# A change to a kernel

A Trainium2 kernel in Tile for eight cores. Each change is traced through the code before it is run; then its result is given, and at the end why.

## The inputs

From the reference program:

~~~python
kernel_name = 'mk_sandwich_d2_jaxref_r8_893c63'
~~~

The reference program's inputs, by name, type and shape, before any split over the cores:

~~~text
L0_attn_x: bfloat16 [4, 512, 256]
L0_attn_A_log: bfloat16 [256, 16]
L0_attn_D: bfloat16 [256]
L0_attn_W_xproj: bfloat16 [96, 256]
L0_attn_W_dt: bfloat16 [256, 64]
L0_attn_b_dt: bfloat16 [256]
L0_ffn_gamma: bfloat16 [256]
L0_ffn_beta: bfloat16 [256]
L0_ffn_weight: bfloat16 [256, 256]
L0_ffn_bias: bfloat16 [256]
L0_ffn_alpha: bfloat16 [256]
L1_attn_W_delta: bfloat16 [256, 128]
L1_attn_W_dt: bfloat16 [128, 256]
L1_attn_b_dt: bfloat16 [256]
L1_attn_W_B: bfloat16 [256, 16]
L1_attn_W_C: bfloat16 [256, 16]
L1_attn_A_log: bfloat16 [256, 16]
L1_attn_D: bfloat16 [256]
L1_ffn_gate_w: bfloat16 [16, 256]
L1_ffn_w1: bfloat16 [16, 176, 256]
L1_ffn_w2: bfloat16 [16, 256, 176]
L1_ffn_w3: bfloat16 [16, 176, 256]
L1_ffn_sw1: bfloat16 [352, 256]
L1_ffn_sw2: bfloat16 [256, 352]
L1_ffn_sw3: bfloat16 [352, 256]
~~~

## The kernel

This version passes the check below.

~~~python
from concourse import mybir
from concourse import replica_groups as rg
from concourse.masks import make_identity
F32 = mybir.dt.float32
BF = mybir.dt.bfloat16
HF = mybir.dt.float16
AF = mybir.ActivationFunctionType
ALU = mybir.AluOpType
ET = mybir.EngineType
EPS = 1e-5
NG = 8
SEG = 130
def input_shard_spec():
    return {}
def kernel(tc, ins, outs):
    nc = tc.nc
    V, S, P, T = nc.vector, nc.scalar, nc.gpsimd, nc.tensor
    out = outs[0]
    with (
        tc.sbuf_pool(name="const", bufs=1) as cst,
        tc.sbuf_pool(name="work", bufs=2) as wk,
        tc.psum_pool(name="big", bufs=2) as pbig,
        tc.psum_pool(name="misc", bufs=2) as pmisc,
        tc.psum_pool(name="acc", bufs=2) as pacc,
        tc.manual_schedule(),
    ):
        st_in = [[cst.tile([128, 32], HF, name=f"sti{l}{c}") for c in range(2)] for l in range(2)]
        st_out = [[cst.tile([128, 32], HF, name=f"sto{l}{c}") for c in range(2)] for l in range(2)]
        og = cst.tile([128, 8, 2, 256], BF, name="og")
        WG = [cst.tile([128, 8, 768], BF, name=f"wg{s}") for s in range(3)]
        shared = [st_in[l][c][:] for l in range(2) for c in range(2)] + [og[:]] + [w[:] for w in WG]
        xs2 = cst.tile([128, 2, 256], BF, name="xs2")
        xs = [xs2[:, c, :] for c in range(2)]
        w1n = cst.tile([128, 3, 256], BF, name="w1n")
        w3n = cst.tile([128, 3, 256], BF, name="w3n")
        w2n = cst.tile([128, 2, 384], BF, name="w2n")
        def arms(engines):
            for arm in tc.SwitchCoreId(engines, n=128):
                yield arm.logical, arm.logical % 8, arm.node_id_4
        S.preload_act_table_set("natural_log_exp_and_others")
        x_in = ins["L0_attn_x"]
        for _, r, _n in arms([ET.SP]):
            b, q = r // 2, r % 2
            nc.sync.dma_start(
                out=xs2[:], in_=x_in[b].rearrange("(c q p) d -> q p c d", c=2, q=2)[q]
            )
        def load(shape, src, name, dt=BF):
            t = cst.tile(shape, dt, name=name)
            nc.sync.dma_start(out=t[:], in_=src)
            return t
        def brow(src, name):
            return load([128, 256], src[:].unsqueeze(0).broadcast_to([128, 256]), name)
        wx = load([96, 256], ins["L0_attn_W_xproj"][:, :], "wx")
        wdt0 = load([128, 2, 64], ins["L0_attn_W_dt"][:, :].rearrange("(k p) r -> p k r", p=128), "wdt0")
        al0 = load([128, 2, 16], ins["L0_attn_A_log"][:, :].rearrange("(k p) n -> p k n", p=128), "al0")
        bd0 = load([1, 256], ins["L0_attn_b_dt"][:].unsqueeze(0), "bd0")
        al1 = load([128, 2, 16], ins["L1_attn_A_log"][:, :].rearrange("(k p) n -> p k n", p=128), "al1")
        D0 = brow(ins["L0_attn_D"], "D0")
        fw = load([128, 2, 256], ins["L0_ffn_weight"][:, :].rearrange("(k p) i -> p k i", p=128), "fw")
        gbr = cst.tile([4, 128], BF, name="gbr")
        nc.sync.dma_start(out=gbr[0:2, :], in_=ins["L0_ffn_gamma"][:].rearrange("(k p) -> k p", p=128))
        nc.sync.dma_start(out=gbr[2:4, :], in_=ins["L0_ffn_beta"][:].rearrange("(k p) -> k p", p=128))
        fbias = load([1, 256], ins["L0_ffn_bias"][:].unsqueeze(0), "fbias")
        alpha = brow(ins["L0_ffn_alpha"], "alpha")
        w1f = ins["L1_ffn_w1"][:, :, :].rearrange("e i d -> (e i) d")
        w3f = ins["L1_ffn_w3"][:, :, :].rearrange("e i d -> (e i) d")
        w2, sw1, sw2, sw3 = ins["L1_ffn_w2"], ins["L1_ffn_sw1"], ins["L1_ffn_sw2"], ins["L1_ffn_sw3"]
        for _, r, _n in arms([ET.SP]):
            j0 = r * 384
            nr = min(384, 2816 - j0)
            ns = nr // 128
            nc.sync.dma_start(out=w1n[:, 0:ns, :], in_=w1f[j0:j0 + nr, :].rearrange("(s p) d -> p s d", p=128))
            nc.sync.dma_start(out=w3n[:, 0:ns, :], in_=w3f[j0:j0 + nr, :].rearrange("(s p) d -> p s d", p=128))
            j = j0
            while j < j0 + nr:
                e = j // 176
                je = min((e + 1) * 176, j0 + nr)
                nc.sync.dma_start(
                    out=w2n[:, :, j - j0:je - j0],
                    in_=w2[e, :, j - e * 176:je - e * 176].rearrange("(k p) i -> p k i", p=128),
                )
                j = je
            if ns < 3:
                ms = (3 - ns) * 128
                nc.sync.dma_start(out=w1n[:, ns:3, :], in_=sw1[0:ms, :].rearrange("(s p) d -> p s d", p=128))
                nc.sync.dma_start(out=w3n[:, ns:3, :], in_=sw3[0:ms, :].rearrange("(s p) d -> p s d", p=128))
                nc.sync.dma_start(out=w2n[:, :, nr:384], in_=sw2[:, 0:ms].rearrange("(k p) i -> p k i", p=128))
        wdel = load([128, 2, 128], ins["L1_attn_W_delta"][:, :].rearrange("(k p) r -> p k r", p=128), "wdel")
        wdt1 = load([128, 256], ins["L1_attn_W_dt"][:, :], "wdt1")
        bd1 = load([1, 256], ins["L1_attn_b_dt"][:].unsqueeze(0), "bd1")
        wbc = cst.tile([128, 2, 32], BF, name="wbc")
        nc.sync.dma_start(out=wbc[:, :, 0:16], in_=ins["L1_attn_W_B"][:, :].rearrange("(k p) n -> p k n", p=128))
        nc.sync.dma_start(out=wbc[:, :, 16:32], in_=ins["L1_attn_W_C"][:, :].rearrange("(k p) n -> p k n", p=128))
        D1 = brow(ins["L1_attn_D"], "D1")
        gw = load([16, 256], ins["L1_ffn_gate_w"][:, :], "gw")
        s1n = load([96, 256], sw1[256:352, :], "s1n")
        s3n = load([96, 256], sw3[256:352, :], "s3n")
        s2n = load([128, 2, 96], sw2[:, 256:352].rearrange("(k p) i -> p k i", p=128), "s2n")
        idf = cst.tile([128, 128], F32, name="idf")
        idh = cst.tile([128, 128], HF, name="idh")
        idb = cst.tile([128, 128], BF, name="idb")
        epst = cst.tile([128, 2], F32, name="epst")
        P.memset(epst[:, 0:1], EPS)
        P.memset(epst[:, 1:2], EPS * EPS)
        make_identity(nc, idb[:])
        P.tensor_copy(idh[:], idb[:])
        P.tensor_copy(idf[:], idb[:])
        ones = cst.tile([1, 128], BF, name="ones")
        P.memset(ones[:], 1.0)
        zrow = cst.tile([1, 256], BF, name="zrow")
        P.memset(zrow[:], 0.0)
        NAA = 5
        aas = [cst.tile([128, NG, SEG], F32, name=f"aa{i}") for i in range(NAA)]
        bbs = [cst.tile([128, NG, SEG], HF, name=f"bb{i}") for i in range(NAA)]
        for i in range(NAA):
            P.memset(aas[i][:, :, 0:2], 0.0)
            P.memset(bbs[i][:, :, 0:1], 0.0)
        for l in range(2):
            for c in range(2):
                P.memset(st_in[l][c][:], 0.0)
        def mps(shape, dt=F32):
            return pmisc.tile(shape, dt, name="mps")
        with tc.collective(replica_groups=[list(range(8))], shared_outs=shared, sems=20) as cc:
            sst = {}
            si = 0
            for l in range(2):
                for c in range(2):
                    for g in range(4):
                        sst[l, c, g] = cc.sems[si]
                        si += 1
            s_out = cc.sems[si:si + 2]
            s_w = cc.sems[si + 2]
            for _, r, _n in arms([ET.Pool]):
                for l in range(2):
                    for c in range(2):
                        for g4 in range(4):
                            if r % 2 == 1 or c == 1:
                                cc.wait_inc(sst[l, c, g4], 16, acquire=[st_in[l][c][:, g4 * 8:(g4 + 1) * 8]])
            selE = cst.tile([16, 16, 176], HF, name="selE")
            def rstd_of(var_ap, scale=1.0, eps=0):
                r = wk.tile([128, 1], F32, name="rstd", bufs=8)
                S.activation(r[:], var_ap, AF.Ln, bias=epst[:, eps:eps + 1], scale=scale)
                S.activation(r[:], r[:], AF.Exp, scale=-0.5)
                return r
            def stats(src):
                st = wk.tile([128, 6], F32, name="st", bufs=8)
                mv = wk.tile([128, 2], F32, name="mv", bufs=8)
                V.bn_stats(st[:], src)
                V.bn_aggr(mv[:], st[:])
                return mv
            def transposed(src16, name):
                ps = mps([128, 2, 128], HF)
                for k in range(2):
                    T.transpose(ps[:, k, :], src16[:, k * 128:(k + 1) * 128], idh[:])
                xT = wk.tile([128, 2, 128], HF, name=name, bufs=4)
                S.copy(xT[:], ps[:])
                return xT
            def neg_exp(al, name):
                a = cst.tile([128, 32], F32, name=name)
                S.activation(a[:], al[:].rearrange("p k n -> p (k n)"), AF.Exp)
                return a
            dg = [cst.tile([128, 32, 128], HF, name=f"dg{l}") for l in range(2)]
            wxT = cst.tile([128, 2, 96], BF, name="wxT")
            wdT0 = cst.tile([64, 256], BF, name="wdT0")
            pres = {}
            def attn_pre(l, c, x):
                first = l == 0 and c == 0
                mv = stats(x)
                rs = rstd_of(mv[:, 1:2])
                yield
                xh = wk.tile([128, 256], HF, name="xh")
                V.tensor_scalar(xh[:], x, mv[:, 0:1], rs[:], ALU.subtract, ALU.mult)
                xT = transposed(xh, "xT")
                yield
                xn = wk.tile([128, 256], F32, name="xn")
                V.tensor_scalar(xn[:], x, mv[:, 0:1], rs[:], ALU.subtract, ALU.mult)
                dx = wk.tile([128, 256], F32, name="dx")
                V.tensor_tensor(dx[:], xn[:], (D0, D1)[l][:], ALU.mult)
                if l == 0:
                    ps = mps([96, 128])
                    for k in range(2):
                        T.matmul(ps[:], wxT[:, k, :], xT[:, k, :], start=(k == 0), stop=(k == 1))
                    pj = wk.tile([96, 128], HF, name="pj")
                    S.copy(pj[:], ps[:])
                    dtp, bc, base = pj[0:64, :], pj[64:96, :], 64
                else:
                    ps = mps([128, 128])
                    for k in range(2):
                        T.matmul(ps[:], wdel[:, k, :], xT[:, k, :], start=(k == 0), stop=(k == 1))
                    dpt = wk.tile([128, 128], HF, name="dpt")
                    S.copy(dpt[:], ps[:])
                    ps2 = mps([32, 128])
                    for k in range(2):
                        T.matmul(ps2[:], wbc[:, k, :], xT[:, k, :], start=(k == 0), stop=(k == 1))
                    bct = wk.tile([32, 128], HF, name="bct")
                    S.copy(bct[:], ps2[:])
                    dtp, bc, base = dpt[:], bct[:], 0
                yield
                wdT = wdT0 if l == 0 else wdt1
                bd = bd0 if l == 0 else bd1
                ps = mps([128, 2, 128])
                for k in range(2):
                    T.matmul(ps[:, k, :], wdT[:, k * 128:(k + 1) * 128], dtp, start=True, stop=False)
                    T.matmul(ps[:, k, :], bd[:, k * 128:(k + 1) * 128], ones[:], start=False, stop=True)
                e = wk.tile([128, 2, 128], F32, name="sp")
                S.activation(e[:], ps[:], AF.Abs)
                S.activation(e[:], e[:], AF.Exp, scale=-1.0)
                S.activation(e[:], e[:], AF.Ln, bias=1.0)
                yield
                BC = [wk.tile([128, 16, 128], HF, name=f"bc{i}") for i in range(2)]
                def bcast(i, g, eng):
                    pb = pbig.tile([128, NG, 128], F32, name="pb")
                    for n in range(NG):
                        row = base + i * 16 + g * NG + n
                        T.matmul(
                            pb[:, n, :], idh[base:base + 32, row:row + 1].broadcast_to([32, 128]), bc,
                            start=True, stop=True,
                        )
                    (V.tensor_copy if eng is V else S.copy)(BC[i][:, g * NG:(g + 1) * NG, :], pb[:])
                if first:
                    bcast(0, 0, V)
                dt = wk.tile([128, 2, 128], HF, name="dt")
                V.scalar_tensor_tensor(dt[:], ps[:], 0.0, e[:], ALU.max, ALU.add)
                u = wk.tile([128, 2, 128], HF, name="u")
                V.tensor_tensor(u[:], dt[:], xT[:], ALU.mult)
                pres[l, c] = p = dict(dx=dx, dt=dt, u=u, B=BC[0], C=BC[1])
                if not first:
                    bcast(0, 0, S)
                p["ready"] = 1
                yield
                bcast(0, 1, S)
                p["ready"] = 4
                yield
                bcast(1, 0, S)
                yield
                bcast(1, 1, S)
                p["c"] = True
            aab, bbb = [None] * 16, [None] * 16
            yps = {}
            STG = [(0, 0), (0, 1), (1, 0), (1, 1)]
            def can_prep(i):
                p = pres.get(STG[i // 4])
                return p is not None and p.get("ready", 0) > min(i % 2, 1)
            def prep(i):
                l, c = STG[i // 4]
                p = pres[l, c]
                k, g = divmod(i % 4, 2)
                aa, bb = aas[i % NAA], bbs[i % NAA]
                pd = pbig.tile([128, NG, 128], F32, name="pb")
                for n in range(NG):
                    T.matmul(pd[:, n, :], dg[l][:, (i % 4) * NG + n, :], p["dt"][:, k, :], start=True, stop=True)
                S.activation(aa[:, :, 2:SEG], pd[:], AF.Exp)
                (V if i < 2 else P).tensor_tensor(
                    bb[:, :, 2:SEG],
                    p["u"][:, k, :].unsqueeze(1).broadcast_to([128, NG, 128]),
                    p["B"][:, g * NG:(g + 1) * NG, :],
                    ALU.mult,
                )
            def scan(i):
                l, c = STG[i // 4]
                g4 = i % 4
                aa, bb = aas[i % NAA], bbs[i % NAA]
                if g4 == 0:
                    yps[l, c] = yp = pacc.tile([128, 256], F32, name="yp")
                    T.matmul(yp[:], zrow[:, 0:128], zrow[:], start=True, stop=False, skip_group_check=True)
                V.tensor_copy(bb[:, :, 1:2], st_in[l][c][:, g4 * 8:(g4 + 1) * 8].unsqueeze(2))
                hh = wk.tile([128, NG, SEG], HF, name="hh")
                V.tensor_tensor_scan(
                    hh[:].rearrange("p n t -> p (n t)"),
                    aa[:].rearrange("p n t -> p (n t)"),
                    bb[:].rearrange("p n t -> p (n t)"),
                    0.0, ALU.mult, ALU.add,
                )
                so = st_out[l][c]
                V.tensor_copy(so[:, g4 * 8:(g4 + 1) * 8].unsqueeze(2), hh[:, :, SEG - 1:SEG])
                for lg, r, node in arms([ET.Pool]):
                    dc = c if r % 2 == 0 else 1
                    if r % 2 == 0 or c == 0:
                        pi = rg.get_cc_xor_peer_info(lg, 1, node_id_4=node)
                        cc.remote_dma(
                            st_in[l][dc][:, g4 * 8:(g4 + 1) * 8], so[:, g4 * 8:(g4 + 1) * 8],
                            remote_sem=sst[l, dc, g4], pid=pi.peer_pid,
                            routing_id=pi.peer_routing_id, dma_engine_mask=pi.peer_dma_mask,
                        )
                return hh
            def readout(i, hh):
                l, c = STG[i // 4]
                k, g = divmod(i % 4, 2)
                yp = yps[l, c]
                hc = wk.tile([128, NG, 128], HF, name="hc")
                V.tensor_tensor(hc[:], hh[:, :, 2:SEG], pres[l, c]["C"][:, g * NG:(g + 1) * NG, :], ALU.mult)
                for n in range(NG):
                    T.matmul(
                        yp[:, k * 128:(k + 1) * 128], hc[:, n, :], idh[:], start=False,
                        stop=(i % 4 == 3 and n == NG - 1), skip_group_check=True,
                    )
            def yout(l, c):
                y = wk.tile([128, 256], F32, name="y")
                V.tensor_tensor(y[:], yps[l, c][:], pres[l, c]["dx"][:], ALU.add)
                return y
            def residual(x, y_ap, name, res, outap=None):
                mv = stats(y_ap)
                rs = rstd_of(mv[:, 1:2])
                yield
                t = wk.tile([128, 256], F32, name="rt")
                V.tensor_scalar(t[:], y_ap, mv[:, 0:1], rs[:], ALU.subtract, ALU.mult)
                if outap is None:
                    xo = wk.tile([128, 256], F32, name=name)
                    V.tensor_tensor(xo[:], t[:], x, ALU.add)
                    res[name] = xo[:]
                else:
                    V.tensor_tensor(outap, t[:], x, ALU.add)
            X = {}
            def ffn(c):
                y = yout(0, c)
                yield from residual(xs[c], y[:], f"x1_{c}", X)
                x = X[f"x1_{c}"]
                mv = stats(x)
                rs = rstd_of(mv[:, 1:2], scale=1.0 + EPS, eps=1)
                yield
                z = wk.tile([128, 256], F32, name="z")
                V.tensor_scalar(z[:], x, mv[:, 0:1], rs[:], ALU.subtract, ALU.mult)
                ps = mps([128, 2, 128])
                for k in range(2):
                    T.transpose(ps[:, k, :], z[:, k * 128:(k + 1) * 128], idf[:])
                aT = wk.tile([128, 2, 128], BF, name="aT")
                for k in range(2):
                    S.activation(aT[:, k, :], ps[:, k, :], AF.Sign, scale=gbf[:, k:k + 1], bias=gbf[:, 2 + k:3 + k])
                yield
                fp = mps([128, 256])
                T.matmul(fp[:], aT[:, 0, :], fwT[:, 0, :], start=True, stop=False)
                T.matmul(fp[:], aT[:, 1, :], fwT[:, 1, :], start=False, stop=False)
                T.matmul(fp[:], ones[:], fbias[:], start=False, stop=True)
                f = wk.tile([128, 256], F32, name="f")
                V.tensor_tensor(f[:], fp[:], alpha[:], ALU.mult)
                yield from residual(x, f[:], f"x2_{c}", X)
                yield from attn_pre(1, c, X[f"x2_{c}"])
            def moe(c):
                last = c == 1
                y = yout(1, c)
                yield from residual(X[f"x2_{c}"], y[:], f"x3_{c}", X)
                x = X[f"x3_{c}"]
                mv = stats(x)
                rs = rstd_of(mv[:, 1:2])
                yield
                xh = wk.tile([128, 256], HF, name="xh")
                V.tensor_scalar(xh[:], x, mv[:, 0:1], rs[:], ALU.subtract, ALU.mult)
                xT = transposed(xh, "xT")
                yield
                gp = mps([128, 16])
                for k in range(2):
                    T.matmul(gp[:], xT[:, k, :], gwT[:, k, :], start=(k == 0), stop=(k == 1))
                order = [r * 3 + s for s in range(3) for r in range(8)] + [24]
                groups = [order[i:i + 4] for i in range(0, 25, 4)]
                acc = pacc.tile([128, 256], F32, name="yp")
                wr = wk.tile([128, 24, 128], BF, name="wr")
                pend = {}
                def up(gi):
                    gr = groups[gi]
                    nb = len(gr)
                    R = 96 if gr[0] == 24 else 128
                    pab = pbig.tile([128, 2, 4, 128], F32, name="pb")
                    for i, j in enumerate(gr):
                        for m in range(2):
                            for k in range(2):
                                if j < 24:
                                    o = m * 256 + k * 128
                                    lh = WG[j % 3][:, j // 3, o:o + 128]
                                else:
                                    lh = sT[:, m, k, :]
                                T.matmul(pab[0:R, m, i, :], lh, xT[:, k, :], start=(k == 0), stop=(k == 1))
                    sl = wk.tile([128, 4, 128], BF, name="sl")
                    S.activation(sl[0:R, 0:nb, :], pab[0:R, 0, 0:nb, :], AF.Silu)
                    hp = wk.tile([128, 4, 128], BF, name="hp")
                    V.tensor_tensor(hp[0:R, 0:nb, :], sl[0:R, 0:nb, :], pab[0:R, 1, 0:nb, :], ALU.mult)
                    pend[gi] = hp
                nd = [0]
                def down(gi):
                    gr = groups[gi]
                    hp = pend.pop(gi)
                    nr = sum(j < 22 for j in gr)
                    src = hp
                    if nr:
                        hw = wk.tile([128, 4, 128], BF, name="hw")
                        (V if last else P).tensor_tensor(
                            hw[:, 0:nr, :], hp[:, 0:nr, :], wr[:, gi * 4:gi * 4 + nr, :], ALU.mult
                        )
                    for i, j in enumerate(gr):
                        if j < 24:
                            src = hw if j < 22 else hp
                            lh, rh = src[:, i, :], WG[j % 3][:, j // 3, 512:768]
                        else:
                            lh, rh = hp[0:96, i, :], s2T[:]
                        T.matmul(acc[:], lh, rh, start=(nd[0] == 0), stop=(nd[0] == 24))
                        nd[0] += 1
                m8 = wk.tile([128, 8], F32, name="m8")
                V.max(m8[:], gp[:])
                nm = wk.tile([128, 1], F32, name="nm")
                V.tensor_scalar(nm[:], m8[:, 0:1], -1.0, None, ALU.mult)
                ex = wk.tile([128, 16], F32, name="ex")
                sm = wk.tile([128, 1], F32, name="sm")
                S.activation(ex[:], gp[:], AF.Exp, bias=nm[:], accum_out=sm[:])
                S.preload_act_table_set("silu_and_others")
                up(0)
                yield
                V.reciprocal(sm[:], sm[:])
                mk = wk.tile([128, 16], F32, name="mk")
                V.tensor_scalar(mk[:], gp[:], m8[:, 1:2], sm[:], ALU.is_ge, ALU.mult)
                w = wk.tile([128, 16], HF, name="w")
                V.tensor_tensor(w[:], ex[:], mk[:], ALU.mult)
                ps = mps([16, 128], HF)
                T.transpose(ps[:], w[:], idh[:])
                wT = wk.tile([16, 128], HF, name="wT")
                S.copy(wT[:], ps[:])
                up(1)
                yield
                sE = selE[:].rearrange("e a b -> e (a b)")
                for j0 in range(0, 24, 8):
                    pw = pbig.tile([128, 8, 128], F32, name="pb")
                    js = [j for j in order[j0:j0 + 8] if j < 22]
                    for i, j in enumerate(js):
                        T.matmul(pw[:, i, :], sE[:, j * 128:(j + 1) * 128], wT[:], start=True, stop=True)
                    S.copy(wr[:, j0:j0 + len(js), :], pw[:, 0:len(js), :])
                    gi = j0 // 4
                    down(gi)
                    yield
                    up(gi + 2)
                    yield
                    down(gi + 1)
                    if gi + 3 < 7:
                        up(gi + 3)
                    yield
                S.preload_act_table_set("natural_log_exp_and_others")
                down(6)
                yield
                yield from residual(x, acc[:], None, X, outap=og[:, 0, c, :])
                for lg, r, node in arms([ET.Pool]):
                    if r:
                        pi = rg.get_cc_xor_peer_info(lg, r, node_id_4=node)
                        cc.remote_dma(
                            og[:, r, c, :], og[:, 0, c, :], remote_sem=s_out[c], pid=pi.peer_pid,
                            routing_id=pi.peer_routing_id, dma_engine_mask=pi.peer_dma_mask,
                        )
                    else:
                        tot = sum(
                            bin(rg.get_cc_xor_peer_info(lg ^ o, o, node_id_4=node).peer_dma_mask).count("1")
                            for o in range(1, 8)
                        )
                        cc.wait_inc(s_out[c], tot, acquire=[og[:, 1:8, c, :]])
                ov = out[:, :, :].rearrange("b (c q p) d -> c q p b d", c=2, q=2)
                iv = og[:].rearrange("p (b q) c d -> c q p b d", q=2)
                for _lg, r, _node in arms([ET.SP]):
                    if r == 0:
                        for q in range(2):
                            nc.sync.dma_start(out=ov[c, q], in_=iv[c, q])
            gbf = cst.tile([128, 4], F32, name="gbf")
            fwT = cst.tile([128, 2, 256], BF, name="fwT")
            gwT = cst.tile([128, 2, 16], BF, name="gwT")
            sT = cst.tile([128, 2, 2, 96], BF, name="sT")
            s2T = cst.tile([96, 256], BF, name="s2T")
            wmy = [cst.tile([128, 768], BF, name=f"wmy{s}") for s in range(3)]
            def ffn_weights():
                ps = mps([128, 4], BF)
                T.transpose(ps[:], gbr[:], idb[0:4, 0:4])
                V.tensor_copy(gbf[:], ps[:])
                sgs = []
                for k in range(2):
                    mv = stats(fw[:, k, :])
                    nmu = wk.tile([128, 1], F32, name="nmu")
                    V.tensor_scalar(nmu[:], mv[:, 0:1], -1.0, None, ALU.mult)
                    sg = wk.tile([128, 256], BF, name="sg")
                    S.activation(sg[:], fw[:, k, :], AF.Sign, bias=nmu[:])
                    sgs.append(sg)
                yield
                for k in range(2):
                    ps = mps([128, 2, 128], BF)
                    for i in range(2):
                        T.transpose(ps[:, i, :], sgs[k][:, i * 128:(i + 1) * 128], idb[:])
                    S.copy(fwT[:, :, k * 128:(k + 1) * 128], ps[:])
                    yield
            wtot = [0]
            def moe_weights(s):
                ps = mps([128, 768], BF)
                for k in range(2):
                    T.transpose(ps[:, k * 128:(k + 1) * 128], w1n[:, s, k * 128:(k + 1) * 128], idb[:])
                    T.transpose(ps[:, 256 + k * 128:256 + (k + 1) * 128], w3n[:, s, k * 128:(k + 1) * 128], idb[:])
                    T.transpose(ps[:, 512 + k * 128:512 + (k + 1) * 128], w2n[:, k, s * 128:(s + 1) * 128], idb[:])
                S.copy(wmy[s][:], ps[:])
            def moe_send(s):
                wtot[0] += cc.remote_dma_broadcast_einops(
                    WG[s][:], wmy[s][:], remote_sem=s_w, repeat="R p f -> S p R f"
                )
                if s == 2:
                    cc.wait_inc(s_w, wtot[0], acquire=[w[:] for w in WG])
            def shared_weights():
                ps = mps([128, 2, 16], BF)
                for k in range(2):
                    T.transpose(ps[:, k, :], gw[:, k * 128:(k + 1) * 128], idb[0:16, 0:16])
                S.copy(gwT[:], ps[:])
                yield
                ps = mps([128, 2, 2, 96], BF)
                for m, sn in enumerate((s1n, s3n)):
                    for k in range(2):
                        T.transpose(ps[:, m, k, :], sn[:, k * 128:(k + 1) * 128], idb[0:96, 0:96])
                S.copy(sT[:], ps[:])
                yield
                ps = mps([96, 256], BF)
                for k in range(2):
                    T.transpose(ps[:, k * 128:(k + 1) * 128], s2n[:, k, :], idb[:])
                S.copy(s2T[:], ps[:])
            ps = mps([128, 2, 96], BF)
            for k in range(2):
                T.transpose(ps[:, k, :], wx[:, k * 128:(k + 1) * 128], idb[0:96, 0:96])
            p0 = attn_pre(0, 0, xs[0])
            next(p0)
            V.tensor_copy(wxT[:], ps[:])
            ps = mps([64, 256], BF)
            for k in range(2):
                T.transpose(ps[:, k * 128:(k + 1) * 128], wdt0[:, k, :], idb[:])
            next(p0)
            V.tensor_copy(wdT0[:], ps[:])
            A0 = neg_exp(al0, "A0")
            def dgs(g):
                for i in range(g * 8, g * 8 + 8):
                    V.tensor_scalar(dg[0][:, i, :], idh[:], A0[:, i:i + 1], -1.0, ALU.mult, ALU.mult)
            next(p0)
            dgs(0)
            next(p0)
            next(p0)
            prep(0)
            A1 = neg_exp(al1, "A1")
            P.tensor_scalar(A1[:], A1[:], -1.0, 1.0, ALU.mult, ALU.mult)
            P.tensor_tensor(
                dg[1][:],
                idh[:].unsqueeze(1).broadcast_to([128, 32, 128]),
                A1[:].unsqueeze(2).broadcast_to([128, 32, 128]),
                ALU.mult,
            )
            next(p0)
            dgs(1)
            prep(1)
            next(p0)
            dgs(2)
            dgs(3)
            def chain(*gens):
                for g in gens:
                    yield from g
            def side0():
                for _ in p0:
                    yield
                yield from attn_pre(0, 1, xs[1])
                yield from ffn_weights()
                P.tensor_copy(selE[:], idh[0:16, 0:16].unsqueeze(2).broadcast_to([16, 16, 176]))
            def side2():
                yield from chain(ffn(1), shared_weights())
            sides = [side0(), ffn(0), side2(), moe(0)]
            steps = [3, 2, 2, 2]
            done = 2
            for i in range(16):
                side = sides[i // 4]
                def adv(n):
                    for _ in range(n):
                        next(side, None)
                def more():
                    global_done = done
                    while global_done < min(16, i + NAA) and can_prep(global_done) and global_done < i + (5 if i >= 11 else 3):
                        prep(global_done)
                        global_done += 1
                    return global_done
                while done <= i:
                    adv(1)
                    done = more()
                if i == 12:
                    done = more()
                    assert done == 16
                hh = scan(i)
                done = more()
                adv(steps[i // 4])
                done = more()
                while "c" not in pres[STG[i // 4]]:
                    adv(1)
                readout(i, hh)
                adv(steps[i // 4])
                done = more()
                if 3 <= i < 6:
                    moe_weights(i - 3)
                if 4 <= i < 7:
                    moe_send(i - 4)
                if i % 4 == 3:
                    for _ in side:
                        pass
            for _ in moe(1):
                pass
~~~

## The check

Each version is built for the chip and then run in the instruction-level simulator with its race detector on. The run must end, and the outputs must be finite and agree with the reference within bounds. A version can fail by a data race, a semaphore race, a deadlock, NaN or inf, wrong values, a read of memory that it has not written, or a refusal by the build. The simulator fills memory that was never written with NaN and refuses most reads of bytes that still belong to an earlier tile. Tile gives a tile its slot at its first write; tiles of one tag take their slots in the order in which the code first writes them, while other ready work may be reordered; a deadlock over slots is found when the kernel is built.

## Change 1, to the kernel above

~~~diff
--- before.py
+++ after.py
@@ -167,11 +167,11 @@
                 first = l == 0 and c == 0
                 mv = stats(x)
                 rs = rstd_of(mv[:, 1:2])
-                yield
+                yield (0.5, 0.9)
                 xh = wk.tile([128, 256], HF, name="xh")
                 V.tensor_scalar(xh[:], x, mv[:, 0:1], rs[:], ALU.subtract, ALU.mult)
                 xT = transposed(xh, "xT")
-                yield
+                yield (0.2, 1.2)
                 xn = wk.tile([128, 256], F32, name="xn")
                 V.tensor_scalar(xn[:], x, mv[:, 0:1], rs[:], ALU.subtract, ALU.mult)
                 dx = wk.tile([128, 256], F32, name="dx")
@@ -195,7 +195,7 @@
                     bct = wk.tile([32, 128], HF, name="bct")
                     S.copy(bct[:], ps2[:])
                     dtp, bc, base = dpt[:], bct[:], 0
-                yield
+                yield (0.5, 0.0)
                 wdT = wdT0 if l == 0 else wdt1
                 bd = bd0 if l == 0 else bd1
                 ps = mps([128, 2, 128])
@@ -206,7 +206,7 @@
                 S.activation(e[:], ps[:], AF.Abs)
                 S.activation(e[:], e[:], AF.Exp, scale=-1.0)
                 S.activation(e[:], e[:], AF.Ln, bias=1.0)
-                yield
+                yield (0.0, 2.6)
                 BC = [wk.tile([128, 16, 128], HF, name=f"bc{i}") for i in range(2)]
                 def bcast(i, g, eng):
                     pb = pbig.tile([128, NG, 128], F32, name="pb")
@@ -227,15 +227,15 @@
                 if not first:
                     bcast(0, 0, S)
                 p["ready"] = 1
-                yield
+                yield (0.5, 0.5)
                 bcast(0, 1, S)
                 p["ready"] = 4
-                yield
+                yield (0.0, 1.0)
                 bcast(1, 0, S)
-                yield
+                p["c0"] = True
+                yield (0.0, 1.0)
                 bcast(1, 1, S)
                 p["c"] = True
-            aab, bbb = [None] * 16, [None] * 16
             yps = {}
             STG = [(0, 0), (0, 1), (1, 0), (1, 1)]
             def can_prep(i):
@@ -256,6 +256,11 @@
                     p["B"][:, g * NG:(g + 1) * NG, :],
                     ALU.mult,
                 )
+            def state_in(i):
+                l, c = STG[i // 4]
+                V.tensor_copy(
+                    bbs[i % NAA][:, :, 1:2], st_in[l][c][:, (i % 4) * 8:(i % 4 + 1) * 8].unsqueeze(2)
+                )
             def scan(i):
                 l, c = STG[i // 4]
                 g4 = i % 4
@@ -263,7 +268,8 @@
                 if g4 == 0:
                     yps[l, c] = yp = pacc.tile([128, 256], F32, name="yp")
                     T.matmul(yp[:], zrow[:, 0:128], zrow[:], start=True, stop=False, skip_group_check=True)
-                V.tensor_copy(bb[:, :, 1:2], st_in[l][c][:, g4 * 8:(g4 + 1) * 8].unsqueeze(2))
+                if i == 0:
+                    state_in(0)
                 hh = wk.tile([128, NG, SEG], HF, name="hh")
                 V.tensor_tensor_scan(
                     hh[:].rearrange("p n t -> p (n t)"),
@@ -271,6 +277,8 @@
                     bb[:].rearrange("p n t -> p (n t)"),
                     0.0, ALU.mult, ALU.add,
                 )
+                if i % 4 < 3:
+                    state_in(i + 1)
                 so = st_out[l][c]
                 V.tensor_copy(so[:, g4 * 8:(g4 + 1) * 8].unsqueeze(2), hh[:, :, SEG - 1:SEG])
                 for lg, r, node in arms([ET.Pool]):
@@ -301,7 +309,7 @@
             def residual(x, y_ap, name, res, outap=None):
                 mv = stats(y_ap)
                 rs = rstd_of(mv[:, 1:2])
-                yield
+                yield 0.5, 0.9
                 t = wk.tile([128, 256], F32, name="rt")
                 V.tensor_scalar(t[:], y_ap, mv[:, 0:1], rs[:], ALU.subtract, ALU.mult)
                 if outap is None:
@@ -317,7 +325,7 @@
                 x = X[f"x1_{c}"]
                 mv = stats(x)
                 rs = rstd_of(mv[:, 1:2], scale=1.0 + EPS, eps=1)
-                yield
+                yield 1.1, 0.9
                 z = wk.tile([128, 256], F32, name="z")
                 V.tensor_scalar(z[:], x, mv[:, 0:1], rs[:], ALU.subtract, ALU.mult)
                 ps = mps([128, 2, 128])
@@ -326,7 +334,7 @@
                 aT = wk.tile([128, 2, 128], BF, name="aT")
                 for k in range(2):
                     S.activation(aT[:, k, :], ps[:, k, :], AF.Sign, scale=gbf[:, k:k + 1], bias=gbf[:, 2 + k:3 + k])
-                yield
+                yield 0.2, 2.6
                 fp = mps([128, 256])
                 T.matmul(fp[:], aT[:, 0, :], fwT[:, 0, :], start=True, stop=False)
                 T.matmul(fp[:], aT[:, 1, :], fwT[:, 1, :], start=False, stop=False)
@@ -342,11 +350,11 @@
                 x = X[f"x3_{c}"]
                 mv = stats(x)
                 rs = rstd_of(mv[:, 1:2])
-                yield
+                yield 1.1, 0.9
                 xh = wk.tile([128, 256], HF, name="xh")
                 V.tensor_scalar(xh[:], x, mv[:, 0:1], rs[:], ALU.subtract, ALU.mult)
                 xT = transposed(xh, "xT")
-                yield
+                yield 0.2, 1.6
                 gp = mps([128, 16])
                 for k in range(2):
                     T.matmul(gp[:], xT[:, k, :], gwT[:, k, :], start=(k == 0), stop=(k == 1))
@@ -369,23 +377,37 @@
                                 else:
                                     lh = sT[:, m, k, :]
                                 T.matmul(pab[0:R, m, i, :], lh, xT[:, k, :], start=(k == 0), stop=(k == 1))
-                    sl = wk.tile([128, 4, 128], BF, name="sl")
+                    sl = wk.tile([128, 4, 128], BF, name="sl", bufs=3)
                     S.activation(sl[0:R, 0:nb, :], pab[0:R, 0, 0:nb, :], AF.Silu)
-                    hp = wk.tile([128, 4, 128], BF, name="hp")
+                    pend[gi] = sl, pab
+                def mid(gi):
+                    gr = groups[gi]
+                    nb = len(gr)
+                    R = 96 if gr[0] == 24 else 128
+                    sl, pab = pend[gi]
+                    hp = wk.tile([128, 4, 128], BF, name="hp", bufs=3)
                     V.tensor_tensor(hp[0:R, 0:nb, :], sl[0:R, 0:nb, :], pab[0:R, 1, 0:nb, :], ALU.mult)
                     pend[gi] = hp
+                def gate(gi):
+                    js = [j for j in groups[gi] if j < 22]
+                    if js:
+                        pw = mps([128, 4, 128])
+                        for i, j in enumerate(js):
+                            T.matmul(pw[:, i, :], sE[:, j * 128:(j + 1) * 128], wT[:], start=True, stop=True)
+                        S.copy(wr[:, gi * 4:gi * 4 + len(js), :], pw[:, 0:len(js), :])
+                def weigh(gi):
+                    nr = sum(j < 22 for j in groups[gi])
+                    hw = None
+                    if nr:
+                        hw = wk.tile([128, 4, 128], BF, name="hw", bufs=3)
+                        (V if last else P).tensor_tensor(
+                            hw[:, 0:nr, :], pend[gi][:, 0:nr, :], wr[:, gi * 4:gi * 4 + nr, :], ALU.mult
+                        )
+                    pend[gi] = pend[gi], hw
                 nd = [0]
                 def down(gi):
-                    gr = groups[gi]
-                    hp = pend.pop(gi)
-                    nr = sum(j < 22 for j in gr)
-                    src = hp
-                    if nr:
-                        hw = wk.tile([128, 4, 128], BF, name="hw")
-                        (V if last else P).tensor_tensor(
-                            hw[:, 0:nr, :], hp[:, 0:nr, :], wr[:, gi * 4:gi * 4 + nr, :], ALU.mult
-                        )
-                    for i, j in enumerate(gr):
+                    hp, hw = pend.pop(gi)
+                    for i, j in enumerate(groups[gi]):
                         if j < 24:
                             src = hw if j < 22 else hp
                             lh, rh = src[:, i, :], WG[j % 3][:, j // 3, 512:768]
@@ -402,37 +424,30 @@
                 S.activation(ex[:], gp[:], AF.Exp, bias=nm[:], accum_out=sm[:])
                 S.preload_act_table_set("silu_and_others")
                 up(0)
-                yield
+                yield 0.4, 1.0
                 V.reciprocal(sm[:], sm[:])
                 mk = wk.tile([128, 16], F32, name="mk")
                 V.tensor_scalar(mk[:], gp[:], m8[:, 1:2], sm[:], ALU.is_ge, ALU.mult)
                 w = wk.tile([128, 16], HF, name="w")
                 V.tensor_tensor(w[:], ex[:], mk[:], ALU.mult)
+                up(1)
                 ps = mps([16, 128], HF)
                 T.transpose(ps[:], w[:], idh[:])
                 wT = wk.tile([16, 128], HF, name="wT")
                 S.copy(wT[:], ps[:])
-                up(1)
-                yield
                 sE = selE[:].rearrange("e a b -> e (a b)")
-                for j0 in range(0, 24, 8):
-                    pw = pbig.tile([128, 8, 128], F32, name="pb")
-                    js = [j for j in order[j0:j0 + 8] if j < 22]
-                    for i, j in enumerate(js):
-                        T.matmul(pw[:, i, :], sE[:, j * 128:(j + 1) * 128], wT[:], start=True, stop=True)
-                    S.copy(wr[:, j0:j0 + len(js), :], pw[:, 0:len(js), :])
-                    gi = j0 // 4
-                    down(gi)
-                    yield
-                    up(gi + 2)
-                    yield
-                    down(gi + 1)
-                    if gi + 3 < 7:
-                        up(gi + 3)
-                    yield
-                S.preload_act_table_set("natural_log_exp_and_others")
-                down(6)
-                yield
+                gate(0)
+                yield 0.6, 0.8
+                for g in range(7):
+                    mid(g)
+                    if g + 2 < 7:
+                        up(g + 2)
+                    weigh(g)
+                    gate(g + 1) if g < 6 else S.preload_act_table_set("natural_log_exp_and_others")
+                    yield 0.6 + 0.35 * last, 0.4
+                    down(g)
+                    yield 0.0, 0.5
+                yield 0.0, 1.0
                 yield from residual(x, acc[:], None, X, outap=og[:, 0, c, :])
                 for lg, r, node in arms([ET.Pool]):
                     if r:
@@ -471,13 +486,13 @@
                     sg = wk.tile([128, 256], BF, name="sg")
                     S.activation(sg[:], fw[:, k, :], AF.Sign, bias=nmu[:])
                     sgs.append(sg)
-                yield
+                yield 1.5, 1.0
                 for k in range(2):
                     ps = mps([128, 2, 128], BF)
                     for i in range(2):
                         T.transpose(ps[:, i, :], sgs[k][:, i * 128:(i + 1) * 128], idb[:])
                     S.copy(fwT[:, :, k * 128:(k + 1) * 128], ps[:])
-                    yield
+                    yield 0.0, 1.0
             wtot = [0]
             def moe_weights(s):
                 ps = mps([128, 768], BF)
@@ -497,13 +512,13 @@
                 for k in range(2):
                     T.transpose(ps[:, k, :], gw[:, k * 128:(k + 1) * 128], idb[0:16, 0:16])
                 S.copy(gwT[:], ps[:])
-                yield
+                yield 0.0, 3.0
                 ps = mps([128, 2, 2, 96], BF)
                 for m, sn in enumerate((s1n, s3n)):
                     for k in range(2):
                         T.transpose(ps[:, m, k, :], sn[:, k * 128:(k + 1) * 128], idb[0:96, 0:96])
                 S.copy(sT[:], ps[:])
-                yield
+                yield 0.0, 3.0
                 ps = mps([96, 256], BF)
                 for k in range(2):
                     T.transpose(ps[:, k * 128:(k + 1) * 128], s2n[:, k, :], idb[:])
@@ -512,6 +527,7 @@
             for k in range(2):
                 T.transpose(ps[:, k, :], wx[:, k * 128:(k + 1) * 128], idb[0:96, 0:96])
             p0 = attn_pre(0, 0, xs[0])
+            p1 = attn_pre(0, 1, xs[1])
             next(p0)
             V.tensor_copy(wxT[:], ps[:])
             ps = mps([64, 256], BF)
@@ -526,68 +542,91 @@
             next(p0)
             dgs(0)
             next(p0)
+            next(p1)
+            next(p1)
             next(p0)
             prep(0)
             A1 = neg_exp(al1, "A1")
             P.tensor_scalar(A1[:], A1[:], -1.0, 1.0, ALU.mult, ALU.mult)
-            P.tensor_tensor(
-                dg[1][:],
-                idh[:].unsqueeze(1).broadcast_to([128, 32, 128]),
-                A1[:].unsqueeze(2).broadcast_to([128, 32, 128]),
-                ALU.mult,
-            )
+            P.tensor_copy(selE[:], idh[0:16, 0:16].unsqueeze(2).broadcast_to([16, 16, 176]))
+            for h in range(2):
+                P.tensor_tensor(
+                    dg[1][:, h * 16:(h + 1) * 16, :],
+                    idh[:].unsqueeze(1).broadcast_to([128, 16, 128]),
+                    A1[:, h * 16:(h + 1) * 16].unsqueeze(2).broadcast_to([128, 16, 128]),
+                    ALU.mult,
+                )
+            dgs(1)
             next(p0)
-            dgs(1)
             prep(1)
-            next(p0)
-            dgs(2)
-            dgs(3)
-            def chain(*gens):
-                for g in gens:
-                    yield from g
-            def side0():
-                for _ in p0:
-                    yield
-                yield from attn_pre(0, 1, xs[1])
-                yield from ffn_weights()
-                P.tensor_copy(selE[:], idh[0:16, 0:16].unsqueeze(2).broadcast_to([16, 16, 176]))
-            def side2():
-                yield from chain(ffn(1), shared_weights())
-            sides = [side0(), ffn(0), side2(), moe(0)]
-            steps = [3, 2, 2, 2]
+            def start():
+                dgs(2)
+                yield 1.0, 0.0
+                dgs(3)
+                yield 1.0, 0.0
+            clk = [0.0]
+            class Side:
+                def __init__(self, gen):
+                    self.gen, self.at, self.over = gen, clk[0], False
+                def step(self):
+                    clk[0] = max(clk[0], self.at)
+                    got = next(self.gen, None)
+                    if got is None:
+                        self.over = True
+                    else:
+                        clk[0] += got[0]
+                        self.at = clk[0] + got[1]
+            sides = [Side(start()), Side(p0), Side(p1), Side(ffn_weights())]
+            todo = [lambda: Side(ffn(0)), lambda: Side(ffn(1)), lambda: Side(moe(0))]
             done = 2
+            def more(i):
+                global_done = done
+                while global_done < (16 if i >= 11 else min(16, i + 3)) and can_prep(global_done):
+                    prep(global_done)
+                    global_done += 1
+                return global_done
+            def gap():
+                moved = True
+                while moved:
+                    moved = False
+                    for one in sides:
+                        if not one.over and one.at <= clk[0]:
+                            one.step()
+                            moved = True
+                            break
+            def force():
+                live = [one for one in sides if not one.over]
+                min(live, key=lambda one: one.at).step()
             for i in range(16):
-                side = sides[i // 4]
-                def adv(n):
-                    for _ in range(n):
-                        next(side, None)
-                def more():
-                    global_done = done
-                    while global_done < min(16, i + NAA) and can_prep(global_done) and global_done < i + (5 if i >= 11 else 3):
-                        prep(global_done)
-                        global_done += 1
-                    return global_done
+                if i >= 4 and i % 4 == 0:
+                    sides.insert(0, todo[i // 4 - 1]())
+                    sides[0].at = clk[0] + 0.8
+                if i == 9:
+                    sides.append(Side(shared_weights()))
                 while done <= i:
-                    adv(1)
-                    done = more()
+                    force()
+                    done = more(i)
                 if i == 12:
-                    done = more()
+                    done = more(i)
                     assert done == 16
+                if i % 4 == 0 and i:
+                    state_in(i)
                 hh = scan(i)
-                done = more()
-                adv(steps[i // 4])
-                done = more()
-                while "c" not in pres[STG[i // 4]]:
-                    adv(1)
+                clk[0] += 2.5
+                done = more(i)
+                gap()
+                done = more(i)
+                while "c" not in pres[STG[i // 4]] and not (i % 2 == 0 and "c0" in pres[STG[i // 4]]):
+                    force()
                 readout(i, hh)
-                adv(steps[i // 4])
-                done = more()
+                clk[0] += 0.6
+                gap()
+                done = more(i)
                 if 3 <= i < 6:
                     moe_weights(i - 3)
                 if 4 <= i < 7:
                     moe_send(i - 4)
-                if i % 4 == 3:
-                    for _ in side:
-                        pass
+            while not all(one.over for one in sides):
+                force()
             for _ in moe(1):
                 pass
~~~

### Trace

1. The hunks, in order.
 - `attn_pre`: yields now carry pairs of numbers; a flag `c0` is added; the unused `aab, bbb` go.
 - `state_in(i)`: takes over the copy from `st_in` into column 1 of `bbs[i % NAA]`. It is called in `scan` for i == 0, after each scan with i % 4 < 3, and from the main loop for i = 4, 8, 12.
 - `residual`, `ffn`, `moe`, `ffn_weights`, `shared_weights`: yields carry pairs.
 - `moe`: `up` is split into `up`/`mid`; `gate` moves the weight broadcast from tag `pb` to tag `mps` in [128, 4, 128] F32 tiles; `weigh` is split from `down`; `sl`, `hp`, `hw` get bufs=3.
 - Start-up: `p1` is created early and stepped twice; `selE` is written earlier; the `dg[1]` build is halved; `dgs(1)` moves ahead; `dgs(2)` and `dgs(3)` move into a generator `start()`.
 - Driver: `Side` objects with a clock, `gap()`, `force()`, and a new `more(i)`; the drain at `i % 4 == 3` goes.

2. Yields. `Side.step` reads `got[0]` and `got[1]`. Every generator that it drives yields a pair: `attn_pre`, `residual`, `ffn`, `moe`, the two weight generators and `start`. A bare `yield` would give None and set `over` wrongly, but none is left in them. The final `for _ in moe(1)` ignores the values.

3. `state_in`. Could the earlier copy overwrite something still needed? `state_in(1)` writes `bbs[1][:, :, 1:2]`, while `prep(1)` writes `2:SEG`, so the bytes are disjoint. For i = 5 the slot is 0, last read by scan 0, which precedes it on the Vector engine and is tracked by Tile. Each i gets one copy: 0 inside `scan(0)`, 1 to 3 after scans 0 to 2, 4 from the loop, and so on.

4. Cross-core order. `state_in(i + 1)` now stands before the send of group i. On an odd core, `state_in(1)` waits for the even core's group 1 of chunk 0. The even core produces groups 0 to 3 of that chunk from zeros (`P.memset(st_in[l][c][:], 0.0)`, with no wait for r even and c == 0). It therefore needs nothing from the odd core until `state_in(4)`. Even i = 4 and 5 need the odd core's groups 0 and 1 of chunk 0, which rest only on sends already made. No cycle closes here.

5. PSUM space. `pb` holds 8 * 128 * 4 = 4096 bytes, two banks, times 2 slots: 4 banks. `mps` now peaks at 4 * 128 * 4 = 2048 bytes, one bank, times 2: 2 banks. `yp` takes 2. The total stays at 8 banks, which is what the Trainium skill's PSUM page gives. The broadcast matmuls use start=True on separate columns and accumulate nothing, so the bank-wide clearing of written-bits does no harm.

6. Start-up, traced by counting `next(p0)`. Calls 1 and 2 reach the yields after the statistics and after `xT`. Call 3 reaches the projection yield, and `dgs(0)` follows. Call 4 reaches the yield after `e`. Then come two `next(p1)`, and call 5 runs `bcast(0, 0, V)` and sets `p["ready"] = 1`. `prep(0)` reads `dg[0][:, 0:8]`, written by `dgs(0)`. Next `dgs(1)` fills indices 8 to 15, and call 6 runs `bcast(0, 1, S)` and sets `p["ready"] = 4`. `prep(1)` reads `dg[0][:, 8:16]`, which is written. So far each operand has its writer.

7. Who writes `dg[0][:, 16:32]`? Only `dgs(2)` and `dgs(3)`, now in the body of `start()`. Building `Side(start())` runs none of that body; only `step()` calls `next(self.gen, None)`. `step()` is reached only through `gap()` or `force()`.

8. Loop trip i = 0, with done = 2. `while done <= i:` is 2 <= 0, false, so no `force()`. `scan(0)` is emitted and `clk[0] += 2.5`. Then `done = more(i)` comes before `gap()`. In `more(0)` the limit is min(16, 3) = 3, and 2 < 3. `can_prep(2)` looks at `pres[(0, 0)]` with ready 4 and tests 4 > min(0, 1) = 0, which is true. So `prep(2)` is emitted now.

9. What does `prep(2)` read? Its matmul takes `dg[l][:, (i % 4) * NG + n, :]`, that is `dg[0][:, 16:24, :]`. At this point only indices 0 to 15 have been written. `dgs(2)` is emitted afterwards, by the first `gap()` of i = 0. Could Tile still place the write first? Dependencies come from the traced access history, so a write traced after a read is a write-after-read, and the write must wait for the matmul. The removed lines were `dgs(2)` and `dgs(3)` ahead of the loop; nothing printed replaces them before this read.

10. What do those bytes hold? `dg0` is a tile of the bufs=1 `const` pool with its own name, so no earlier tile of its tag owned the slot. They were never written, and the simulator fills such memory with NaN. The matmul puts NaN in `pd`, `S.activation(aa[:, :, 2:SEG], pd[:], AF.Exp)` carries it into `aas[2]`, and `scan(2)` carries it into `hh` and on to the output. The event can be named as the unwritten read or as the NaN it yields; the stated fill makes NaN the symptom.

11. `prep(3)`, briefly. At i = 0 the limit stays 3. The `gap()` at clk 2.5 steps `start()` to its first yield, costing 1.0 and setting `at` = 3.5; the clock is then 3.5, so it is stepped again and `dgs(3)` is emitted. `prep(3)` is admitted at i = 1, so it is in order. Only `prep(2)` is too early.

12. `moe` slots. `up(g + 2)` leaves two `pb` tiles held across yields, so a `prep` between them would wait for a later `mid`. For moe(0), `assert done == 16` at i = 12 puts every prep ahead unless `force()` steps moe(0) earlier in that trip; whether the assertion holds depends on the clock, and it was not followed through. It would fall in tracing, before any run. Steps i = 4 to 11 force sides whenever a prep is lacking, and `more(11)` admits all preps once ready.

13. Weighing. The certain fault is in step 9: on every core and every schedule, `prep(2)` reads eight diagonal matrices before they are written. The possible assertion of step 12 is not shown. The forecast is that NaN appears from the decay of group 2 onward, with the read of unwritten memory as the next likeliest name for the same event.

Verdict before the run: it produces NaN or inf (chance of passing: 3 in 100).

### Result

The version read memory that it had not written, or went out of bounds.

~~~text
concourse.bass_interp.WorkerFailure: Worker process crashed during simulation: 1 (exit code 1), 2 (exit code 1), 3 (exit code 1), 4 (exit code 1), 5 (exit code 1), 6 (exit code 1), 7 (exit code 1), 8 (exit code 1)
Worker 1 raised RuntimeError: Attempt to read data for sbuf tensor dg0_2551 (id: 58) accessed memory that's uninitialized
(The other workers' errors are in this exception's `raised`, and on stderr.)
~~~

## Trying a fix

Step 9 of the trace found this fault: dg0 in the message is `dg[0]`, whose indices 16 to 23 `prep(2)` reads before `start()` is stepped. The repair must trace `dgs(2)` ahead of the loop; `dgs(3)` can stay in `start()`, since `prep(3)` comes one trip later.

~~~diff
--- before.py
+++ after.py
@@ -560,7 +560,6 @@
             next(p0)
             prep(1)
+            dgs(2)
             def start():
-                dgs(2)
-                yield 1.0, 0.0
                 dgs(3)
                 yield 1.0, 0.0
~~~

`prep(2)` then has its writer before it, and the first `gap()` emits `dgs(3)` before `prep(3)`. The risk is `assert done == 16`. Counted with the patch, ffn(1) is due at 52.9 and the last `gap()` of i = 11 stands at 53.0, so preps 13 to 15 follow, by a narrow margin. `ffn(1)` ends at i = 13, before `moe(0)` holds two `pb` slots, so no slot deadlock is expected. Chance of passing: 87 in 100.

The patched version passed the check.

The run confirms the order: the patch cures the fault, and `assert done == 16` held; the patched version was not run on a chip. "must trace `dgs(2)` ahead of the loop" is too strong: a test in `can_prep` of the blocks already traced would serve too. The patch gives up `dgs(2)` as a clocked side step, so it stands ahead of `scan(0)`. `can_prep` still tests only `ready`, so `prep(3)` relies on the first `gap()`.

## Why change 1 failed

The rule comes from the message and the code: where a matmul reads bytes of a tile that the core itself writes, they must be written by an instruction traced before the read. Before the change `dgs(2)` and `dgs(3)` stood as plain calls ahead of the loop, so every later `prep` had its diagonals, and `can_prep` did not need to test for them.

A chip would be harmed as well (not run): Tile makes the later write wait for the earlier read, so the decay of group 2 comes from whatever bytes lay there.

The trace in hindsight. The cause was right, but the printed failure is a refused read, not NaN. Steps 8 and 9 decided it.

Step 10 is false in "makes NaN the symptom": the message is "accessed memory that's uninitialized", and the run stopped there. Step 13 repeats it with "NaN appears from the decay of group 2 onward".

Step 12's doubt about `assert done == 16` is settled: the message comes from simulation, so tracing had already passed the assertion. The patched version keeps that line and the same `pb` tiles held across yields, and passes.

To carry over. When operand-building code moves into a generator that a scheduler steps, check that those writes are traced before every consumer that reads them, either by the fixed order of the calls or by a test in the gate that admits the consumer. Start with the first call made before any step.
